# A change to a kernel

A Trainium2 kernel in Tile for eight cores. Each change is traced through the code before it is run; then its result is given, and at the end why.

## The inputs

From the reference program:

~~~python
kernel_name = 'mk_prb_d1_jaxref_r4_6976b7'
~~~

The reference program's inputs, by name, type and shape, before any split over the cores:

~~~text
L0_attn_x: bfloat16 [4, 2048, 256]
L0_attn_Wq: bfloat16 [256, 1024]
L0_attn_Wk: bfloat16 [256, 1024]
L0_attn_Wv: bfloat16 [256, 512]
L0_attn_conv_q: bfloat16 [1024, 4]
L0_attn_conv_k: bfloat16 [1024, 4]
L0_attn_conv_v: bfloat16 [512, 4]
L0_attn_Wb: bfloat16 [256, 8]
L0_attn_Wa: bfloat16 [256, 8]
L0_attn_A_log: bfloat16 [8]
L0_attn_dt_bias: bfloat16 [8]
L0_attn_Wg: bfloat16 [256, 512]
L0_attn_norm_w: bfloat16 [64]
L0_attn_Wo: bfloat16 [512, 256]
L0_ffn_Wg: bfloat16 [256, 8]
L0_ffn_W1: bfloat16 [8, 256, 512]
L0_ffn_b1: bfloat16 [8, 512]
L0_ffn_W2: bfloat16 [8, 512, 256]
L0_ffn_b2: bfloat16 [8, 256]
~~~

## The kernel

This version passes the check below.

~~~python
import concourse.bass as bass
import concourse.tile as tile
from concourse import mybir
from concourse.kernels.custom_comms.mesh import tile_mesh_allgather_device
F32 = mybir.dt.float32
BF16 = mybir.dt.bfloat16
F16 = mybir.dt.float16
I32 = mybir.dt.int32
AF = mybir.ActivationFunctionType
OP = mybir.AluOpType
AX = mybir.AxisListType
P = 128
NT = 16
NG = 4
H = 4
DV = 64
E = 4
NE = 8
OWN = 8
NS = 23
LEVELS = (2, 4, 8, 16, 32, 64)
def input_shard_spec():
    b = ("core_a", "core_b")
    return {
        "L0_attn_x": (b, None, None),
        "L0_attn_Wq": (None, "hbm"),
        "L0_attn_Wk": (None, "hbm"),
        "L0_attn_Wv": (None, "hbm"),
        "L0_attn_conv_q": ("hbm", None),
        "L0_attn_conv_k": ("hbm", None),
        "L0_attn_conv_v": ("hbm", None),
        "L0_attn_Wb": (None, "hbm"),
        "L0_attn_Wa": (None, "hbm"),
        "L0_attn_A_log": ("hbm",),
        "L0_attn_dt_bias": ("hbm",),
        "L0_attn_Wg": (None, "hbm"),
        "L0_attn_Wo": ("hbm", None),
    }
def bc(ap, axis, n):
    a = ap.unsqueeze(axis)
    shape = list(a.shape)
    shape[axis] = n
    return a.to_broadcast(shape)
def kernel(tc, ins, outs):
    nc = tc.nc
    ins = {k: v[tuple(slice(None) for _ in v.shape)] for k, v in ins.items()}
    out = outs[0]
    V, S, G, PE = nc.vector, nc.scalar, nc.gpsimd, nc.tensor
    x_d = ins["L0_attn_x"]
    pid = V.partition_id()
    own0 = V.snap((pid % 2) * OWN)
    half0 = V.snap(pid % 2)
    from contextlib import ExitStack
    with ExitStack() as st:
        cst = st.enter_context(tc.sbuf_pool(name="cst", bufs=1))
        wk = st.enter_context(tc.sbuf_pool(name="wk", bufs=2))
        ps = st.enter_context(tc.psum_pool(name="ps", bufs=1))
        late = st.enter_context(tc.sbuf_pool(name="late", bufs=1))
        wsrc_cm = tc.sbuf_pool(name="wsrc", bufs=1)
        wsrc = wsrc_cm.__enter__()
        setup_cm = tc.sbuf_pool(name="setup", bufs=1)
        su = setup_cm.__enter__()
        def psum(tag, shape, dt=F32, bufs=2):
            return ps.tile(shape, dt, name=tag, tag=tag, bufs=bufs)
        x2 = cst.tile([P, 2, NT, 256], BF16, name="x2", tag="x2")
        x_sb, xn_all = x2[:, 0], x2[:, 1]
        xr = x_d[0].rearrange("(n p) d -> p n d", p=P)
        for g in range(NG):
            (nc.sync if g % 2 == 0 else nc.scalar).dma_start(
                out=x_sb[:, 4 * g:4 * g + 4, :], in_=xr[:, 4 * g:4 * g + 4, :])
        wsm = cst.tile([P, 2, 16], BF16, name="wsm")
        for i, (nm, c0, c1) in enumerate((("L0_ffn_Wg", 0, 8), ("L0_attn_Wb", 8, 12), ("L0_attn_Wa", 12, 16))):
            nc.sync.dma_start(out=wsm[:, :, c0:c1], in_=ins[nm].rearrange("(k p) c -> p k c", p=P))
        alog = cst.tile([P, H], BF16, name="alog")
        nc.sync.dma_start(out=alog[:], in_=ins["L0_attn_A_log"].partition_broadcast(P))
        dtb = cst.tile([P, H], BF16, name="dtb")
        nc.sync.dma_start(out=dtb[:], in_=ins["L0_attn_dt_bias"].partition_broadcast(P))
        cw = cst.tile([P, 2, H, 4], BF16, name="cw")
        wkq = cst.tile([P, 2, 2, 512], BF16, name="wkq")
        for w, nm in enumerate("kq"):
            nc.scalar.dma_start(out=cw[:, w], in_=ins["L0_attn_conv_" + nm].rearrange("(h p) j -> p h j", p=P))
            nc.scalar.dma_start(out=wkq[:, w], in_=ins["L0_attn_W" + nm].rearrange("(k p) c -> p k c", p=P))
        wrawv = wsrc.tile([P, 2, 256], BF16, name="wrawv")
        cwbv = wsrc.tile([P, 256, 4], BF16, name="cwbv")
        nc.scalar.dma_start(out=wrawv[:], in_=ins["L0_attn_Wv"].rearrange("(k p) c -> p k c", p=P))
        nc.scalar.dma_start(out=cwbv[:], in_=ins["L0_attn_conv_v"].partition_broadcast(P))
        b1 = cst.tile([P, 512], BF16, name="b1")
        V.memset(b1[:], 0.0)
        nc.sync.dma_start(out=b1[0:NE, :], in_=ins["L0_ffn_b1"])
        dram = st.enter_context(tc.tile_pool(name="dram", bufs=1, space=bass.MemoryType.DRAM))
        xn_d = dram.tile([OWN * P, 256], BF16, name="xn_d")
        y_d = dram.tile([NS * P, 256], BF16, name="y_d")
        wg = cst.tile([P, 2, 256], BF16, name="wg")
        nc.sync.dma_start(out=wg[:], in_=ins["L0_attn_Wg"].rearrange("(k p) c -> p k c", p=P))
        wo_raw = su.tile([P, 2, 256], BF16, name="wo_raw")
        nc.sync.dma_start(out=wo_raw[:], in_=ins["L0_attn_Wo"].rearrange("(k p) c -> p k c", p=P))
        nw = cst.tile([P, 1], BF16, name="nw")
        for r in range(2):
            nc.sync.dma_start(out=nw[64 * r:64 * r + 64, :], in_=ins["L0_attn_norm_w"].unsqueeze(1))
        b2 = cst.tile([P, 256], BF16, name="b2")
        V.memset(b2[:], 0.0)
        nc.sync.dma_start(out=b2[0:NE, :], in_=ins["L0_ffn_b2"])
        i32f = cst.tile([P, P], F32, name="i32f")
        G.memset(i32f[:], 0.0)
        G.affine_select(out=i32f[:], in_=i32f[:], compare_op=OP.not_equal, fill=1.0, base=0,
                        pattern=[[-1, P]], channel_multiplier=1)
        ib = cst.tile([P, P], BF16, name="ib")
        G.tensor_copy(ib[:], i32f[:])
        ih = cst.tile([P, P], F16, name="ih")
        G.tensor_copy(ih[:], i32f[:])
        u128 = cst.tile([P, P], F32, name="u128")
        G.memset(u128[:], 1.0)
        G.affine_select(out=u128[:], in_=u128[:], compare_op=OP.is_ge, fill=0.0, base=0,
                        pattern=[[1, P]], channel_multiplier=-1)
        ones32 = cst.tile([P, P], F32, name="ones32")
        G.memset(ones32[:], 1.0)
        onesb = cst.tile([P, P], BF16, name="onesb")
        G.memset(onesb[:], 1.0)
        rev8 = cst.tile([P, 8], F32, name="rev8")
        for e in range(8):
            G.memset(rev8[:, e:e + 1], 8.0 - e)
        negm = cst.tile([P, P], BF16, name="negm")
        G.memset(negm[:], 0.0)
        G.affine_select(out=negm[:], in_=negm[:], compare_op=OP.is_ge, fill=-1e30, base=0,
                        pattern=[[1, P]], channel_multiplier=-1)
        us = cst.tile([P, P], BF16, name="us")
        G.memset(us[:], 1.0)
        G.affine_select(out=us[:], in_=us[:], compare_op=OP.is_ge, fill=0.0, base=-1,
                        pattern=[[1, P]], channel_multiplier=-1)
        iok = cst.tile([P, NS], F32, name="iok")
        G.iota(iok[:], pattern=[[1, NS]], base=0, channel_multiplier=0, allow_small_or_imprecise_dtypes=True)
        ior = cst.tile([P, P], F32, name="ior")
        G.iota(ior[:], pattern=[[1, P]], base=0, channel_multiplier=0, allow_small_or_imprecise_dtypes=True)
        iot = cst.tile([P, OWN], F32, name="iot")
        G.iota(iot[:], pattern=[[P, OWN]], base=0, channel_multiplier=1, allow_small_or_imprecise_dtypes=True)
        iop = cst.tile([P, 1], F32, name="iop")
        G.iota(iop[:], pattern=[[0, 1]], base=0, channel_multiplier=1, allow_small_or_imprecise_dtypes=True)
        alt = cst.tile([P, 3], F32, name="alt")
        G.memset(alt[:], 1.0)
        G.memset(alt[:, 1:2], 0.0)
        sel = cst.tile([96, 32], BF16, name="sel")
        G.tensor_tensor(sel[:], ib[0:96, 0:32], ib[0:96, 32:64], OP.add)
        G.tensor_tensor(sel[:], sel[:], ib[0:96, 64:96], OP.add)
        dg = cst.tile([P, 2, H, 4, P], BF16, name="dg")
        for w in range(2):
            G.tensor_tensor(dg[:, w].rearrange("p h j c -> p (h j) c"), bc(ib[:], 1, 16),
                            bc(cw[:, w].rearrange("p h j -> p (h j)"), 2, P), OP.mult)
        wfv = cst.tile([P, 2, 4, 256], BF16, name="wfv")
        for k in range(2):
            for j in range(4):
                G.tensor_tensor(wfv[:, k, j, :], wrawv[:, k, :], cwbv[:, :, j], OP.mult)
        def rsqrt(pool, xin, shape, tagp, iters=3):
            it = pool.tile(shape, I32, name=tagp + "i", tag=tagp + "i")
            y = pool.tile(shape, F32, name=tagp + "y", tag=tagp + "y")
            t = pool.tile(shape, F32, name=tagp + "t", tag=tagp + "t")
            V.tensor_scalar(it[:], xin.bitcast(I32), 1, None, OP.logical_shift_right)
            V.tensor_scalar(y[:].bitcast(I32), it[:], -1.0, float(0x5F3759DF), OP.mult, OP.add)
            for _ in range(iters):
                V.tensor_tensor(t[:], y[:], y[:], OP.mult)
                V.scalar_tensor_tensor(t[:], xin, -0.5, t[:], OP.mult, OP.mult)
                V.scalar_tensor_tensor(y[:], t[:], 1.5, y[:], OP.add, OP.mult)
            return y
        mv = cst.tile([P, NT, 2], F32, name="mv")
        xnT = cst.tile([P, 2, 3 + NT * P], BF16, name="xnT")
        G.memset(xnT[:, :, 0:3], 0.0)
        sm_ps = psum("pA", [P, NT, 16])
        for t in range(NT):
            bs = wk.tile([P, 6], F32, name="bs", bufs=4)
            V.bn_stats(bs[:], x_sb[:, t, :])
            V.bn_aggr(mv[:, t, :], bs[:])
        ve = su.tile([P, NT], F32, name="ve")
        V.tensor_scalar(ve[:], mv[:, :, 1], 1e-5, None, OP.add)
        rstd = rsqrt(cst, ve[:], [P, NT], "ln")
        nmr = su.tile([P, NT], F32, name="nmr")
        V.scalar_tensor_tensor(nmr[:], mv[:, :, 0], -1.0, rstd[:], OP.mult, OP.mult)
        for g in range(NG):
            xT = su.tile([P, 2, 512], BF16, name="xT", bufs=3)
            for k in range(2):
                pt = psum("pB", [P, 512], BF16)
                for i in range(4):
                    t = 4 * g + i
                    PE.transpose(pt[:, i * P:(i + 1) * P], x_sb[:, t, k * P:(k + 1) * P], ib[:])
                S.activation(xT[:, k, :], pt[:], AF.Copy)
            for i in range(4):
                t = 4 * g + i
                for k in range(2):
                    PE.matmul(sm_ps[:, t, :], xT[:, k, i * P:(i + 1) * P], wsm[:, k, :], start=(k == 0), stop=(k == 1))
        cs_ps = psum("pB", [P, 16])
        for k in range(2):
            PE.matmul(cs_ps[:], onesb[:], wsm[:, k, :], start=(k == 0), stop=(k == 1))
        csum = cst.tile([P, 16], F32, name="csum")
        V.tensor_copy(csum[:], cs_ps[:])
        z = cst.tile([P, NT, 16], F32, name="z")
        tmp = su.tile([P, NT, 16], F32, name="ztmp")
        V.tensor_tensor(tmp[:], bc(mv[:, :, 0], 2, 16), bc(csum[:], 1, NT), OP.mult)
        V.tensor_tensor(z[:], sm_ps[:], tmp[:], OP.subtract)
        V.tensor_tensor(z[:], z[:], bc(rstd[:], 2, 16), OP.mult)
        for g in range(NG):
            xns = []
            for i in range(4):
                t = 4 * g + i
                xn = xn_all[:, t, :]
                if i % 2 == 0:
                    V.tensor_scalar(xn, x_sb[:, t, :], mv[:, t, 0:1], rstd[:, t:t + 1], OP.subtract, OP.mult)
                else:
                    S.activation(xn, x_sb[:, t, :], AF.Identity, bias=nmr[:, t:t + 1], scale=rstd[:, t:t + 1])
                xns.append(xn)
            for k in range(2):
                pt = psum("pC", [P, 512], BF16, bufs=3)
                for i in range(4):
                    PE.transpose(pt[:, i * P:(i + 1) * P], xn_all[:, 4 * g + i, k * P:(k + 1) * P], ib[:])
                dst = xnT[:, k, 3 + g * 512:3 + (g + 1) * 512]
                if k == 0:
                    V.tensor_copy(dst, pt[:])
                else:
                    S.activation(dst, pt[:], AF.Copy)
        xo = late.tile([P, OWN, 256], BF16, name="xo", tag="kq", bufs=3)
        V.tensor_copy(xo[:], xn_all[:, bass.ds(own0, OWN), :])
        nc.sync.dma_start(out=xn_d[:].rearrange("(n p) d -> p n d", p=P), in_=xo[:])
        gate_acts = []
        def sm(name, shape=None, pool=None):
            return (pool or su).tile(shape or [P, NT, H], F32, name=name)
        ab = sm("ab")
        V.scalar_tensor_tensor(ab[:], z[:, :, 8:12], -1.0, z[:, :, 8:12], OP.mult, OP.min)
        eb = sm("eb")
        S.activation(eb[:], ab[:], AF.Exp)
        nb = sm("nb")
        V.scalar_tensor_tensor(nb[:], z[:, :, 8:12], 0.0, eb[:], OP.is_ge, OP.max)
        V.tensor_scalar(eb[:], eb[:], 1.0, None, OP.add)
        V.reciprocal(eb[:], eb[:])
        beta = cst.tile([P, NT, H], F32, name="beta")
        V.tensor_tensor(beta[:], nb[:], eb[:], OP.mult)
        u = sm("u")
        V.tensor_tensor(u[:], z[:, :, 12:16], bc(dtb[:], 1, NT), OP.add)
        au = sm("au")
        V.scalar_tensor_tensor(au[:], u[:], -1.0, u[:], OP.mult, OP.min)
        yy = sm("yy")
        S.activation(yy[:], au[:], AF.Exp)
        ea = sm("ea", [P, H])
        S.activation(ea[:], alog[:], AF.Exp)
        ww = sm("ww")
        V.tensor_scalar(ww[:], yy[:], 1.0, None, OP.add)
        ln = sm("ln")
        gate_acts.append(S.activation(ln[:], ww[:], AF.Ln))
        wm = sm("wm")
        V.tensor_scalar(wm[:], ww[:], -1.0, None, OP.add)
        isz = sm("isz")
        V.tensor_scalar(isz[:], wm[:], 0.0, None, OP.is_equal)
        V.tensor_tensor(wm[:], wm[:], isz[:], OP.add)
        V.tensor_tensor(ln[:], ln[:], isz[:], OP.add)
        V.reciprocal(wm[:], wm[:])
        V.tensor_tensor(ln[:], ln[:], wm[:], OP.mult)
        V.tensor_tensor(ln[:], ln[:], yy[:], OP.mult)
        V.scalar_tensor_tensor(ln[:], u[:], 0.0, ln[:], OP.max, OP.add)
        gg = cst.tile([P, NT, H], F32, name="gg")
        V.scalar_tensor_tensor(gg[:], ln[:], -1.0, bc(ea[:], 1, NT), OP.mult, OP.mult)
        ggf = gg[:].rearrange("p n h -> p (n h)")
        gc_ps = psum("pB", [P, 64])
        PE.matmul(gc_ps[:], u128[:], ggf, start=True, stop=True)
        gcum = cst.tile([P, 64], F32, name="gcum")
        V.tensor_copy(gcum[:], gc_ps[:])
        ngc = cst.tile([P, 64], F32, name="ngc")
        V.tensor_scalar(ngc[:], gcum[:], -1.0, None, OP.mult)
        l = su.tile([P, OWN, NE], F32, name="l")
        V.tensor_copy(l[:], z[:, bass.ds(own0, OWN), 0:NE])
        def first_onehot(lv, tagp):
            m = sm(tagp + "m", [P, OWN])
            V.tensor_reduce(m[:], lv, AX.X, OP.max)
            eq = sm(tagp + "eq", [P, OWN, NE])
            V.tensor_tensor(eq[:], lv, bc(m[:], 2, NE), OP.is_equal)
            V.tensor_tensor(eq[:], eq[:], bc(rev8[:], 1, OWN), OP.mult)
            mx = sm(tagp + "mx", [P, OWN])
            V.tensor_reduce(mx[:], eq[:], AX.X, OP.max)
            V.tensor_tensor(eq[:], eq[:], bc(mx[:], 2, NE), OP.is_equal)
            return m, eq
        ma, oh1 = first_onehot(l[:], "r1")
        l2 = sm("l2", [P, OWN, NE])
        V.scalar_tensor_tensor(l2[:], oh1[:], -1e30, l[:], OP.mult, OP.add)
        mb, oh2 = first_onehot(l2[:], "r2")
        apad = su.tile([P, 2 * OWN, NE], BF16, name="apad")
        G.memset(apad[:, 0:OWN, :], 0.0)
        V.tensor_tensor(apad[:, OWN:, :], oh1[:], oh2[:], OP.add)
        rk_ps = psum("pB", [P, OWN, NE])
        PE.matmul(rk_ps[:], us[:], apad[:, OWN:, :], start=True, stop=False)
        for sh in range(1, OWN):
            PE.matmul(rk_ps[:], onesb[:], apad[:, OWN - sh:2 * OWN - sh, :], start=False, stop=(sh == OWN - 1))
        ct_ps = psum("pB", [P, NE])
        for n in range(OWN):
            PE.matmul(ct_ps[:], onesb[:], apad[:, OWN + n, :], start=(n == 0), stop=(n == OWN - 1))
        cti = su.tile([P, NE], I32, name="cti")
        V.tensor_scalar(cti[:], ct_ps[:], 127.0, None, OP.add)
        V.tensor_scalar(cti[:], cti[:], 7, None, OP.logical_shift_right)
        pre = [su.tile([P, 2 * NE], F32, name="pre%d" % i) for i in range(4)]
        for t in pre:
            G.memset(t[:, 0:NE], 0.0)
        V.tensor_copy(pre[0][:, NE:], cti[:])
        for i, sh in enumerate((1, 2, 4)):
            V.tensor_tensor(pre[i + 1][:, NE:], pre[i][:, NE:], pre[i][:, NE - sh:2 * NE - sh], OP.add)
        ends_ = pre[3][:, NE:]
        base = pre[3][:, NE - 1:2 * NE - 1]
        slot = sm("slot", [P, OWN, NE])
        V.scalar_tensor_tensor(slot[:], bc(base, 1, OWN), float(P), rk_ps[:], OP.mult, OP.add)
        idx = []
        slf = su.tile([P, 2, OWN], F32, name="slf")
        for i, oh in enumerate((oh1, oh2)):
            V.tensor_tensor(oh[:], oh[:], slot[:], OP.mult)
            V.tensor_reduce(slf[:, i, :], oh[:], AX.X, OP.add)
        sli = cst.tile([P, 2, OWN], mybir.dt.uint32, name="sli")
        V.tensor_copy(sli[:], slf[:])
        row = su.tile([P, 2 * OWN], mybir.dt.uint32, name="row")
        til = su.tile([P, 2 * OWN], mybir.dt.uint32, name="til")
        slv = sli[:].rearrange("p i n -> p (i n)")
        V.tensor_scalar(row[:], slv, P - 1, None, OP.bitwise_and)
        V.tensor_scalar(til[:], slv, 7, None, OP.logical_shift_right)
        rowf = su.tile([P, 2 * OWN], F32, name="rowf")
        V.tensor_copy(rowf[:], row[:])
        tilf = su.tile([P, 2, OWN], F32, name="tilf")
        V.tensor_copy(tilf[:].rearrange("p i n -> p (i n)"), til[:])
        ohp = su.tile([P, 2 * OWN, P], F16, name="ohp")
        V.tensor_tensor(ohp[:], bc(rowf[:], 2, P), bc(ior[:], 1, 2 * OWN), OP.is_equal)
        ohk = su.tile([P, 2, OWN, NS], F16, name="ohk")
        for i in range(2):
            V.tensor_tensor(ohk[:, i], bc(tilf[:, i], 2, NS), bc(iok[:], 1, OWN), OP.is_equal)
            V.tensor_tensor(ohk[:, i], ohk[:, i], bc(iot[:], 2, NS), OP.mult)
        tk_ps = psum("pB", [P, NS])
        for x in range(2 * OWN):
            PE.matmul(tk_ps[:], ohp[:, x, :], ohk[:, x // OWN, x % OWN, :], start=(x == 0), stop=(x == 2 * OWN - 1))
        tok = cst.tile([P, NS], mybir.dt.uint32, name="tok")
        V.tensor_copy(tok[:], tk_ps[:])
        cmp_ = su.tile([P, NS, NE], F32, name="cmp_")
        V.tensor_tensor(cmp_[:], bc(ends_, 1, NS), bc(iok[:], 2, NE), OP.is_le)
        eidf = su.tile([P, NS], F32, name="eidf")
        V.tensor_reduce(eidf[:], cmp_[:], AX.X, OP.add)
        V.tensor_scalar(eidf[:], eidf[:], float(NE - 1), None, OP.min)
        eid = cst.tile([1, NS], I32, name="eid")
        V.tensor_copy(eid[:], eidf[0:1, :])
        eoh = cst.tile([P, NS], BF16, name="eoh")
        V.tensor_scalar(eoh[:], eidf[:], iop[:], None, OP.is_equal)
        own = cst.tile([P, 2], F32, name="own")
        V.tensor_copy(own[:], alt[:, bass.ds(half0, 2)])
        F = cst.tile([P, OWN, 256], BF16, name="F")
        V.tensor_copy(F[:], x_sb[:, bass.ds(own0, OWN), :])
        lm = cst.tile([P, len(LEVELS), 64], F32, name="lm")
        G.memset(lm[:], -1.0)
        for li, s in enumerate(LEVELS):
            v = lm[:, li, :].rearrange("p (m c) -> p m c", c=s)
            G.affine_select(out=v, in_=v, compare_op=OP.is_ge, fill=0.0, base=0,
                            pattern=[[-2 * s, 64 // s], [0, s]], channel_multiplier=1)
            G.affine_select(out=v, in_=v, compare_op=OP.is_ge, fill=0.0, base=s - 1,
                            pattern=[[2 * s, 64 // s], [0, s]], channel_multiplier=-1)
            G.affine_select(out=v, in_=v, compare_op=OP.not_equal, fill=1.0, base=-s,
                            pattern=[[-2 * s, 64 // s], [-1, s]], channel_multiplier=1)
        m1f = su.tile([P, 64, 2], F32, name="m1f")
        G.memset(m1f[:], 0.0)
        G.affine_select(out=m1f[:, :, 0:1], in_=m1f[:, :, 0:1], compare_op=OP.not_equal, fill=-1.0, base=-1,
                        pattern=[[-2, 64], [0, 1]], channel_multiplier=1)
        G.affine_select(out=m1f[:], in_=m1f[:], compare_op=OP.not_equal, fill=1.0, base=0,
                        pattern=[[-2, 64], [-1, 2]], channel_multiplier=1)
        m1 = cst.tile([P, P], F16, name="m1")
        G.tensor_copy(m1[:], m1f[:].rearrange("p a b -> p (a b)"))
        wo = cst.tile([P, 2, 256], BF16, name="wo")
        nwf = cst.tile([P, 1], F32, name="nwf")
        V.tensor_copy(nwf[:], nw[:])
        V.tensor_scalar(wo[:], wo_raw[:], nwf[:], None, OP.mult)
        NP = NT // 2
        d_phase = [True]
        pairs = {}
        S0 = wk.tile([P, H, DV], F32, name="Sd")
        G.memset(S0[:], 0.0)
        Sb0 = wk.tile([P, H, DV], BF16, name="Sb")
        G.memset(Sb0[:], 0.0)
        state = {"Sd": S0, "Sb": Sb0}
        silu_after = list(gate_acts)
        silus = []
        def silu(out_, in_):
            with ExitStack() as es:
                for a in silu_after:
                    es.enter_context(tc.issue_after(a.ins))
                silus.append(S.activation(out_, in_, AF.Silu))
        def proj_steps(p):
            d = pairs.setdefault(p, {})
            t0 = p * 256
            steps = []
            def alloc():
                d["kq"] = late.tile([P, H, 2, 256], BF16, name="kq", tag="kq", bufs=3)
                d["vg"] = late.tile([P, 2, 2, 256], BF16, name="vg", bufs=5)
                d["sq"] = late.tile([P, H, 2, 256], BF16, name="sq", bufs=1)
            def qk(h):
                def f():
                    if h == 0:
                        alloc()
                        pT = d["pT"] = late.tile([P, H, 2, 259], BF16, name="pT", bufs=2)
                        if p == 0:
                            G.memset(pT[:, :, :, 0:3], 0.0)
                        else:
                            G.tensor_copy(pT[:, :, :, 0:3], pairs[p - 1]["pT"][:, :, :, 256:259])
                    pT = d["pT"]
                    pp = psum("pA", [P, 2, 256])
                    for w in range(2):
                        for k in range(2):
                            PE.matmul(pp[:, w, :], wkq[:, w, k, h * P:(h + 1) * P],
                                      xnT[:, k, t0 + 3:t0 + 259], start=(k == 0), stop=(k == 1))
                    S.activation(pT[:, h, :, 3:259], pp[:], AF.Copy)
                return f
            def cv_(h):
                def f():
                    pT = d["pT"]
                    cp = psum("pA", [P, 2, 256])
                    for w in range(2):
                        for j in range(4):
                            PE.matmul(cp[:, w, :], dg[:, w, h, j, :], pT[:, h, w, j:j + 256],
                                      start=(j == 0), stop=(j == 3))
                    silu(d["kq"][:, h], cp[:])
                    if h % 2 == 0:
                        V.tensor_tensor(d["sq"][:, h], d["kq"][:, h], d["kq"][:, h], OP.mult)
                    else:
                        S.activation(d["sq"][:, h], d["kq"][:, h], AF.Square)
                return f
            def vgs(i):
                def f():
                    a0 = t0 + i * P
                    pp = psum("pA", [P, 2, 256])
                    n = 0
                    for k in range(2):
                        for j in range(4):
                            PE.matmul(pp[:, 0, :], xnT[:, k, a0 + j:a0 + j + P], wfv[:, k, j, :],
                                      start=(n == 0), stop=(n == 7))
                            n += 1
                    for k in range(2):
                        PE.matmul(pp[:, 1, :], xnT[:, k, a0 + 3:a0 + 3 + P], wg[:, k, :], start=(k == 0), stop=(k == 1))
                    silu(d["vg"][:, i], pp[:])
                return f
            def norms():
                sl = slice(2 * p, 2 * p + 2)
                ss_ps = psum("pB", [P, 2, H, 2])
                for h in range(H):
                    for i in range(2):
                        for w in range(2):
                            PE.matmul(ss_ps[:, i, h, w:w + 1], d["sq"][:, h, w, i * P:(i + 1) * P], onesb[:, 0:1],
                                      start=True, stop=True)
                ss = wk.tile([P, 2, H, 2], F32, name="ss")
                V.tensor_scalar(ss[:], ss_ps[:], 1e-6, None, OP.add)
                rn = rsqrt(wk, ss[:], [P, 2, H, 2], "rn", 2)
                rk = rn[:, :, :, 0]
                d["rkc"] = wk.tile([P, 2, H], F32, name="rkc", bufs=3)
                V.tensor_copy(d["rkc"][:], rk)
                d["bk"] = wk.tile([P, 2, H], F32, name="bk", bufs=3)
                V.tensor_tensor(d["bk"][:], rk, beta[:, sl, :], OP.mult)
                d["nbe"] = wk.tile([P, 2, H], F32, name="nbe", bufs=4)
                V.scalar_tensor_tensor(d["nbe"][:], d["bk"][:], -1.0, eG[:, sl, :], OP.mult, OP.mult)
                d["rkd"] = wk.tile([P, 2, H], F32, name="rkd", bufs=4)
                V.tensor_tensor(d["rkd"][:], rk, eD[:, sl, :], OP.mult)
                d["sq_"] = wk.tile([P, 2, H], F32, name="sq_", bufs=6)
                V.tensor_scalar(d["sq_"][:], rn[:, :, :, 1], float(128 ** -0.5), None, OP.mult)
                d["sqq"] = wk.tile([P, 2, H], F32, name="sqq", bufs=6)
                V.scalar_tensor_tensor(d["sqq"][:], d["sq_"][:], 1.0 / 64, d["sq_"][:], OP.mult, OP.mult)
                d["cv"] = late.tile([P, 2, H, DV], BF16, name="cv", bufs=3)
                V.tensor_tensor(d["cv"][:], d["vg"][:, :, 0, :].rearrange("p n (h d) -> p n h d", h=H),
                                bc(beta[:, sl, :], 3, DV), OP.mult)
            steps += [qk(0), qk(1), cv_(0), cv_(1), qk(2), qk(3), cv_(2), cv_(3), vgs(0), vgs(1)]
            steps.append(norms)
            return steps
        def gram_steps(p):
            d = pairs[p]
            def start():
                kp = psum("pB", [P, 2, H, P], BF16)
                for i in range(2):
                    for h in range(H):
                        PE.transpose(kp[:, i, h, :], d["kq"][:, h, 0, i * P:(i + 1) * P], ib[:])
                d["kt"] = late.tile([P, 2, H, P], BF16, name="kt", bufs=3)
                S.activation(d["kt"][:], kp[:], AF.Copy)
                d["mp"] = late.tile([P, 2, H, 2, P], F16, name="mp", tag="mp", bufs=3)
                d["M"] = late.tile([P, 2, H, P], F16, name="M", bufs=2)
                d["T"] = late.tile([P, 2, H, P], F16, name="T", bufs=2)
                d["Vt"] = late.tile([P, 2, H, P], F16, name="Vt", bufs=3)
            def gram(i, hh):
                def f():
                    cs = slice(i * P, (i + 1) * P)
                    gp = psum("pC", [P, 2, 2, P], bufs=3)
                    for h2 in range(2):
                        h = 2 * hh + h2
                        PE.matmul(gp[:, h2], d["kq"][:, h, 0, cs], d["kq"][:, h, :, cs], start=True, stop=True)
                    for h2 in range(2):
                        h = 2 * hh + h2
                        V.scalar_tensor_tensor(d["mp"][:, i, h], gp[:, h2], d["rkc"][:, i, h:h + 1],
                                               bc(D[:, 2 * p + i, h, :], 1, 2), OP.mult, OP.mult)
                return f
            def nstep(i):
                def f():
                    ap_ = psum("pC", [P, H, P], bufs=3)
                    for h in range(H):
                        PE.matmul(ap_[:, h, :], d["mp"][:, i, h, 0, :], ih[:], start=True, stop=True)
                    M, T = d["M"], d["T"]
                    V.tensor_tensor(M[:, i], ap_[:], bc(d["bk"][:, i, :], 2, P), OP.mult)
                    G.affine_select(out=M[:, i], in_=M[:, i], compare_op=OP.not_equal, fill=1.0, base=0,
                                    pattern=[[0, H], [-1, P]], channel_multiplier=1)
                    V.tensor_tensor(T[:, i], M[:, i], bc(m1[:], 1, H), OP.mult)
                return f
            def vstep(i):
                def f():
                    vp = psum("pC", [P, H, P], bufs=3)
                    for h in range(H):
                        PE.matmul(vp[:, h, :], d["T"][:, i, h, :], ih[:], start=True, stop=True)
                    S.activation(d["Vt"][:, i], vp[:], AF.Copy)
                return f
            return [start] + [gram(i, hh) for i in range(2) for hh in range(2)] + \
                [nstep(0), nstep(1), vstep(0), vstep(1)]
        def inv_steps(p, i0=0, ni=2):
            d = pairs[p]
            steps = []
            def lv(ap, s):
                return ap.rearrange("p (m r c) -> p m r c", r=2, c=s)
            nx = ni * H
            c = {}
            def ystep(li, s):
                def f():
                    yp = psum("pC", [P, nx, 64], bufs=3)
                    for x in range(nx):
                        i, h = i0 + x // H, x % H
                        PE.matmul(yp[:, x, :].rearrange("p (m c) -> p m c", c=s), d["M"][:, i, h, :],
                                  lv(d["Vt"][:, i, h, :], s)[:, :, 1, :], start=True, stop=True)
                    c["Y"] = wk.tile([P, nx, 64], F16, name="Y%d" % ni)
                    V.tensor_tensor(c["Y"][:], yp[:], bc(lm[:, li, :], 1, nx), OP.mult)
                return f
            def wstep(li, s):
                def f():
                    wp = psum("pC", [P, nx, 64], bufs=3)
                    for x in range(nx):
                        i, h = i0 + x // H, x % H
                        PE.matmul(wp[:, x, :], d["T"][:, i, h, :], c["Y"][:, x, :], start=True, stop=True)
                    odd = d["Vt"][:, i0:i0 + ni].rearrange("p i h (m r c) -> p (i h m) r c", r=2, c=s)[:, :, 1, :]
                    S.activation(odd, wp[:].rearrange("p x (m c) -> p (x m) c", c=s), AF.Copy)
                return f
            def tstep(li, s):
                def f():
                    tp = psum("pC", [P, nx, 64], bufs=3)
                    for x in range(nx):
                        i, h = i0 + x // H, x % H
                        PE.matmul(tp[:, x, :].rearrange("p (m c) -> p m c", c=s), d["Vt"][:, i, h, :],
                                  lv(ih[:], s)[:, :, 0, :], start=True, stop=True)
                    ev = d["T"][:, i0:i0 + ni].rearrange("p i h (m r c) -> p (i h m) r c", r=2, c=s)[:, :, 0, :]
                    tv = tp[:].rearrange("p x (m c) -> p (x m) c", c=s)
                    S.activation(ev, tv, AF.Copy)
                return f
            for li, s in enumerate(LEVELS):
                steps.append(ystep(li, s))
                steps.append(wstep(li, s))
                if s < 64:
                    steps.append(tstep(li, s))
            return steps
        def chain_steps(p):
            d = pairs[p]
            steps = []
            def one(i):
                n = 2 * p + i
                cs = slice(i * P, (i + 1) * P)
                c = {}
                def s1():
                    if i == 0:
                        d["o4"] = late2.tile([P, 2, H, DV], F32, name="o4", bufs=4)
                    kqp = psum("pD", [P, 2, H, DV], bufs=1)
                    for w in range(2):
                        for h in range(H):
                            PE.matmul(kqp[:, w, h, :], d["kq"][:, h, w, cs], state["Sb"][:, h, :], start=True, stop=True)
                    rt = wk.tile([P, H, DV], F32, name="rt", bufs=1)
                    V.tensor_tensor(rt[:], kqp[:, 0], bc(d["nbe"][:, i, :], 2, DV), OP.mult)
                    c["R"] = wk.tile([P, H, DV], BF16, name="R")
                    V.tensor_tensor(c["R"][:], rt[:], d["cv"][:, i], OP.add)
                    c["oq"] = wk.tile([P, H, DV], F32, name="oq", bufs=1)
                    V.tensor_tensor(c["oq"][:], kqp[:, 1], bc(eG[:, n, :], 2, DV), OP.mult)
                def s2():
                    up = psum("pD", [P, H, DV], bufs=1)
                    for h in range(H):
                        PE.matmul(up[:, h, :], d["Vt"][:, i, h, :], c["R"][:, h, :], start=True, stop=True)
                    if n < NT - 1:
                        c["U2"] = wk.tile([P, H, DV], BF16, name="U2")
                        V.tensor_tensor(c["U2"][:], up[:], bc(d["rkd"][:, i, :], 2, DV), OP.mult)
                    c["U"] = wk.tile([P, H, DV], BF16, name="U")
                    S.activation(c["U"][:], up[:], AF.Copy)
                def s3():
                    so = psum("pD", [P, 2, H, DV], bufs=1)
                    if n < NT - 1:
                        for h in range(H):
                            PE.matmul(so[:, 0, h, :], d["kt"][:, i, h, :], c["U2"][:, h, :], start=True, stop=True)
                        Sb = wk.tile([P, H, DV], BF16, name="Sb")
                        V.tensor_tensor(Sb[:], so[:, 0], state["Sd"][:], OP.add)
                        if n < NT - 2:
                            S32 = wk.tile([P, H, DV], F32, name="S32")
                            V.tensor_tensor(S32[:], so[:, 0], state["Sd"][:], OP.add)
                            Sd = wk.tile([P, H, DV], F32, name="Sd")
                            G.tensor_tensor(Sd[:], S32[:], bc(dec[:, n + 1, :], 2, DV), OP.mult)
                            state["Sd"] = Sd
                        state["Sb"] = Sb
                    for h in range(H):
                        PE.matmul(so[:, 1, h, :], d["mp"][:, i, h, 1, :], c["U"][:, h, :], start=True, stop=True)
                    V.tensor_tensor(d["o4"][:, i], c["oq"][:], so[:, 1], OP.add)
                return [s1, s2, s3]
            return [one(0), one(1)]
        def out_steps(p, i0=0, ni=2):
            d = pairs[p]
            c = {}
            last = ni == 1
            def o1():
                o4 = d["o4"][:, i0:i0 + ni].rearrange("p n h d -> p (n h) d")
                eng = V if last else G
                o2 = late2.tile([P, ni * H, DV], F32, name="o2")
                eng.tensor_tensor(o2[:], o4, o4, OP.mult)
                gt = late2.tile([P, ni * H, DV], F32, name="gt", bufs=1)
                G.tensor_tensor(gt[:].rearrange("p (n h) d -> p n (h d)", n=ni),
                                d["o4"][:, i0:i0 + ni].rearrange("p n h d -> p n (h d)"), d["vg"][:, i0:i0 + ni, 1, :], OP.mult)
                os_ = wk.tile([P, ni * H], F32, name="os_")
                V.tensor_reduce(os_[:], o2[:], AX.X, OP.add)
                sqf = d["sq_"][:, i0:i0 + ni].rearrange("p n h -> p (n h)")
                va = wk.tile([P, ni * H], F32, name="va")
                V.tensor_tensor(va[:], d["sqq"][:, i0:i0 + ni].rearrange("p n h -> p (n h)"), os_[:], OP.mult)
                V.tensor_scalar(va[:], va[:], 1e-5, None, OP.add)
                yv = rsqrt(wk, va[:], [P, ni * H], "on", 2)
                fv = wk.tile([P, ni * H], F32, name="fv")
                V.tensor_tensor(fv[:], yv[:], sqf, OP.mult)
                c["og"] = late2.tile([P, ni, 256], BF16, name="og", bufs=2)
                V.tensor_tensor(c["og"][:].rearrange("p n (h d) -> p (n h) d", h=H), gt[:], bc(fv[:], 2, DV), OP.mult)
            def o2_():
                pt = psum("pB", [P, ni, 2, P], BF16)
                for i in range(ni):
                    for k in range(2):
                        PE.transpose(pt[:, i, k, :], c["og"][:, i, k * P:(k + 1) * P], ib[:])
                ot = late2.tile([P, ni, 2, P], BF16, name="ot", bufs=2)
                S.activation(ot[:], pt[:], AF.Copy)
                if i0 == 0:
                    d["part"] = late2.tile([P, 2, 256], BF16, name="part", bufs=2)
                part = d["part"]
                pp = psum("pB", [P, ni, 256])
                for i in range(ni):
                    n = 2 * p + i0 + i
                    for k in range(2):
                        PE.matmul(pp[:, i, :], ot[:, i, k, :], wo[:, k, :], start=(k == 0), stop=(k == 1))
                o = (2 * p + i0) % OWN
                V.scalar_tensor_tensor(part[:, i0:i0 + ni, :], F[:, o:o + ni, :], own[:, p // 4:p // 4 + 1], pp[:],
                                       OP.mult, OP.add)
            def exch():
                if last:
                    every = late.tile([P, 8, 256], BF16, name="everyl", tag="mp", bufs=3)
                else:
                    every = late2.tile([P, 8, 512], BF16, name="every")
                tile_mesh_allgather_device(tc, every[:], d["part"][:, i0:i0 + ni].rearrange("p n d -> p (n d)"),
                                           "R p f -> S p R f", replica_groups=[list(range(8))])
                n0 = 2 * p + i0
                for b in range(4):
                    res = late2.tile([P, ni, 256], BF16, name="res", bufs=3)
                    eng = V if p >= NP - 2 else G
                    eng.tensor_tensor(res[:].rearrange("p n d -> p (n d)"), every[:, 2 * b, :], every[:, 2 * b + 1, :], OP.add)
                    q = nc.scalar if last and b >= 2 else nc.sync
                    q.dma_start(out=out[b].rearrange("(n p) d -> p n d", p=P)[:, n0:n0 + ni, :], in_=res[:])
            return [o1, o2_, exch]
        def ffn_steps():
            steps = []
            xgs = {}
            ys = {}
            def load(q):
                def f():
                    nk = min(4, NS - 4 * q)
                    xg = late.tile([P, 4, 256], BF16, name="xg", bufs=2)
                    for i in range(nk):
                        G.indirect_dma_start(xg[:, i, :], None, xn_d[:],
                                             bass.IndirectOffsetOnAxis(ap=tok[:, 4 * q + i:4 * q + i + 1], axis=0))
                    pt = psum("pB", [P, 4, 2, P], BF16)
                    for i in range(nk):
                        for k in range(2):
                            PE.transpose(pt[:, i, k, :], xg[:, i, k * P:(k + 1) * P], ib[:])
                    xgs[q] = late.tile([P, 4, 2, P], BF16, name="xgT", bufs=2)
                    if d_phase[0]:
                        V.tensor_copy(xgs[q][:, 0:nk], pt[:, 0:nk])
                    else:
                        S.activation(xgs[q][:, 0:nk], pt[:, 0:nk], AF.Copy)
                return f
            def tile_(k):
                def f():
                    xt = xgs[k // 4][:, k % 4]
                    e = nc.sync.value_load(eid[0:1, k:k + 1], min_val=0, max_val=NE - 1)
                    w1 = late.tile([P, 2, 512], BF16, name="w1", bufs=4)
                    nc.sync.dma_start(out=w1[:], in_=ins["L0_ffn_W1"][bass.ds(e, 1)].rearrange("e (k p) c -> p (e k) c", p=P))
                    w2 = late.tile([P, 4, 256], BF16, name="w2", bufs=4)
                    nc.sync.dma_start(out=w2[:], in_=ins["L0_ffn_W2"][bass.ds(e, 1)].rearrange("e (k p) c -> p (e k) c", p=P))
                    oh = eoh[:, k:k + 1].to_broadcast([P, P])
                    hp = psum("pA", [P, 4, P])
                    for m in range(4):
                        for kc in range(2):
                            PE.matmul(hp[:, m, :], w1[:, kc, m * P:(m + 1) * P], xt[:, kc, :],
                                      start=(kc == 0), stop=False)
                        PE.matmul(hp[:, m, :], b1[:, m * P:(m + 1) * P], oh, start=False, stop=True)
                    hT = late.tile([P, 4, P], BF16, name="hT", bufs=3)
                    if d_phase[0]:
                        V.tensor_scalar(hT[:], hp[:], 0.0, None, OP.max)
                    else:
                        S.activation(hT[:], hp[:], AF.Relu)
                    if k % 2 == 0:
                        ys[k // 2] = (psum("pB", [P, 2, 256]), late.tile([P, 2, 256], BF16, name="ysb", bufs=2))
                    yp, ysb = ys[k // 2]
                    for m in range(4):
                        PE.matmul(yp[:, k % 2, :], hT[:, m, :], w2[:, m, :], start=(m == 0), stop=False)
                    PE.matmul(yp[:, k % 2, :], oh, b2[:], start=False, stop=True)
                    if k % 2 == 1 or k == NS - 1:
                        n_ = k % 2 + 1
                        if d_phase[0]:
                            V.tensor_copy(ysb[:, 0:n_], yp[:, 0:n_])
                        else:
                            S.activation(ysb[:, 0:n_], yp[:, 0:n_], AF.Copy)
                        r0 = (k - k % 2) * P
                        nc.sync.dma_start(out=y_d[r0:r0 + n_ * P, :].rearrange("(k p) d -> p k d", p=P), in_=ysb[:, 0:n_])
                return f
            def comb(n):
                def f():
                    acc = late.tile([P, 256], F32, name="acc", bufs=1)
                    for i, w in enumerate((sc1, sc2)):
                        src, dst = (F[:, n, :], acc[:]) if i == 0 else (acc[:], F[:, n, :])
                        yg = late.tile([P, 256], BF16, name="yg", bufs=4)
                        G.indirect_dma_start(yg[:], None, y_d[:], bass.IndirectOffsetOnAxis(ap=sli[:, i, n:n + 1], axis=0))
                        V.scalar_tensor_tensor(dst, yg[:], w[:, n:n + 1], src, OP.mult, OP.add)
                return f
            for k in range(NS):
                if k % 4 == 0:
                    steps.append(load(k // 4))
                steps.append(tile_(k))
            return steps, [comb(n) for n in range(OWN)]
        URG = 300
        def merge(*lists, urgent=0):
            pos = []
            for li, l in enumerate(lists):
                for i, f in enumerate(l):
                    pos.append(((i + 0.5) / len(l), li, i, f))
            for _, li, _, f in sorted(pos, key=lambda v: v[:3]):
                if li < urgent:
                    with tc.high_priority(offset=URG):
                        f()
                else:
                    f()
        p0 = proj_steps(0)
        merge(p0[:-1])
        with ExitStack() as es:
            for a in silus:
                es.enter_context(tc.issue_after(a.ins))
            gt_ps = psum("pB", [P, 64])
            PE.matmul(gt_ps[:], ones32[:], ggf, start=True, stop=True)
            eG = cst.tile([P, NT, H], F32, name="eG")
            S.activation(eG[:].rearrange("p n h -> p (n h)"), gcum[:], AF.Exp)
            dec = cst.tile([P, NT, H], F32, name="dec")
            S.activation(dec[:].rearrange("p n h -> p (n h)"), gt_ps[:], AF.Exp)
            ed_t = sm("ed_t", [P, 64])
            V.tensor_tensor(ed_t[:], gt_ps[:], gcum[:], OP.subtract)
            V.tensor_scalar(ed_t[:], ed_t[:], 0.0, None, OP.min)
            eD = cst.tile([P, NT, H], F32, name="eD")
            S.activation(eD[:].rearrange("p n h -> p (n h)"), ed_t[:], AF.Exp)
            dl = sm("dl", [P, OWN])
            V.tensor_tensor(dl[:], mb[:], ma[:], OP.subtract)
            e2 = sm("e2", [P, OWN])
            S.activation(e2[:], dl[:], AF.Exp)
            s1 = sm("s1", [P, OWN])
            V.tensor_scalar(s1[:], e2[:], 1.0, None, OP.add)
            sc1 = cst.tile([P, OWN], F32, name="sc1")
            V.reciprocal(sc1[:], s1[:])
            sc2 = cst.tile([P, OWN], F32, name="sc2")
            V.tensor_tensor(sc2[:], e2[:], sc1[:], OP.mult)
        p0[-1]()
        D = cst.tile([P, NT, H, P], F16, name="D", tag="x2")
        d_acts = []
        parts_ = []
        def d_half(half):
            g3 = su.tile([P, 3, 32], F32, name="g3", bufs=2)
            V.tensor_copy(g3[:], bc(ggf[:, 32 * half:32 * half + 32], 1, 3))
            gt_ = psum("pD", [96, P], bufs=1)
            PE.matmul(gt_[:], g3[:].rearrange("p r c -> p (r c)"), u128[:], start=True, stop=True)
            parts = su.tile([96, P], BF16, name="parts", bufs=2)
            rem = su.tile([96, P], F32, name="rem", bufs=2)
            V.tensor_copy(parts[:], gt_[:])
            V.tensor_tensor(rem[:], gt_[:], parts[:], OP.subtract)
            for q in (32, 64):
                V.tensor_copy(parts[q:q + 32, :], rem[q:q + 32, :])
            V.tensor_tensor(rem[64:96, :], rem[64:96, :], parts[64:96, :], OP.subtract)
            V.tensor_copy(parts[64:96, :], rem[64:96, :])
            parts_.append(parts)
        def d_step(n):
            def f():
                dp = psum("pC", [P, H, P], bufs=3) if n < 4 else psum("pD", [P, H, P], bufs=1) if n % 2 else psum("pB", [P, H, P])
                for h in range(H):
                    c = 4 * (n % 8) + h
                    PE.matmul(dp[:, h, :], sel[:, c:c + 1].to_broadcast([96, P]), parts_[n // 8][:], start=True, stop=False)
                    PE.matmul(dp[:, h, :], ib[:], negm[:], start=False, stop=True)
                for h in range(H):
                    with ExitStack() as es:
                        for a in silus[:6]:
                            es.enter_context(tc.issue_after(a.ins))
                        d_acts.append(S.activation(D[:, n, h, :], dp[:, h, :], AF.Exp,
                                                   bias=ngc[:, 4 * n + h:4 * n + h + 1]))
            return f
        d_half(0)
        d_half(1)
        merge([d_step(n) for n in range(4)])
        ffn, combs = ffn_steps()
        merge([d_step(n) for n in range(4, NT)], gram_steps(0), ffn[:6], urgent=1)
        silu_after[:] = d_acts
        setup_cm.__exit__(None, None, None)
        wsrc_cm.__exit__(None, None, None)
        late2 = st.enter_context(tc.sbuf_pool(name="late2", bufs=1))
        d_phase[0] = False
        share = [ffn[6:15], ffn[15:22], ffn[22:], combs]
        outs_after = {3: (0, 1), 4: (2, 3), 5: (4,), 6: (5,)}
        for s in range(NP - 1):
            f = share[s] if s < len(share) else []
            urgent = [inv_steps(s)]
            if s >= 1:
                c0, c1 = chain_steps(s - 1)
                urgent.append(c0 + c1)
            merge(*urgent, proj_steps(s + 1) + gram_steps(s + 1), f, urgent=len(urgent))
            for p in outs_after.get(s, ()):
                merge(out_steps(p))
        p = NP - 1
        c0, c1 = chain_steps(p - 1)
        merge(inv_steps(p, 0, 1), inv_steps(p, 1, 1), c0 + c1, urgent=3)
        c0, c1 = chain_steps(p)
        merge(c0, urgent=1)
        merge(c1, out_steps(p - 1), urgent=1)
        merge(out_steps(p, 0, 1))
        merge(out_steps(p, 1, 1))
~~~

## The check

Each version is built for the chip and then run in the instruction-level simulator with its race detector on. The run must end, and the outputs must be finite and agree with the reference within bounds. A version can fail by a data race, a semaphore race, a deadlock, NaN or inf, wrong values, a read of memory that it has not written, or a refusal by the build. The simulator fills memory that was never written with NaN and refuses most reads of bytes that still belong to an earlier tile. Tile gives a tile its slot at its first write; tiles of one tag take their slots in the order in which the code first writes them, while other ready work may be reordered; a deadlock over slots is found when the kernel is built.

## Change 1, to the kernel above

~~~diff
--- before.py
+++ after.py
@@ -803,19 +803,23 @@
         late2 = st.enter_context(tc.sbuf_pool(name="late2", bufs=1))
         d_phase[0] = False
         share = [ffn[6:15], ffn[15:22], ffn[22:], combs]
-        outs_after = {3: (0, 1), 4: (2, 3), 5: (4,), 6: (5,)}
-        for s in range(NP - 1):
+        outs_after = {3: (0, 1), 4: (2, 3), 5: (4,)}
+        for s in range(NP - 2):
             f = share[s] if s < len(share) else []
             urgent = [inv_steps(s)]
             if s >= 1:
                 c0, c1 = chain_steps(s - 1)
                 urgent.append(c0 + c1)
-            merge(*urgent, proj_steps(s + 1) + gram_steps(s + 1), f, urgent=len(urgent))
+            more = proj_steps(s + 2) if s == NP - 3 else []
+            merge(*urgent, proj_steps(s + 1) + gram_steps(s + 1) + more, f, urgent=len(urgent))
             for p in outs_after.get(s, ()):
                 merge(out_steps(p))
         p = NP - 1
+        c0, c1 = chain_steps(p - 2)
+        pairwise = [f for two in zip(inv_steps(p, 0, 1), inv_steps(p, 1, 1)) for f in two]
+        merge(inv_steps(p - 1, 0, 1), inv_steps(p - 1, 1, 1), c0 + c1, gram_steps(p) + pairwise, urgent=4)
         c0, c1 = chain_steps(p - 1)
-        merge(inv_steps(p, 0, 1), inv_steps(p, 1, 1), c0 + c1, urgent=3)
+        merge(c0 + c1, out_steps(p - 2), urgent=1)
         c0, c1 = chain_steps(p)
         merge(c0, urgent=1)
         merge(c1, out_steps(p - 1), urgent=1)
~~~

### Trace

1. Hunks in order.
 - `outs_after` loses the entry for 6.
 - The loop runs s = 0..5.
 - At s = 5, `more` adds `proj_steps(7)` (tags kq, vg, sq, pT, cv, pA, pB).
 - The tail merges `inv_steps(6,0,1)`, `inv_steps(6,1,1)`, chain(5) and `gram_steps(7) + pairwise`, all urgent (pC, pD, pB, and the Y1 tiles from `"Y%d" % ni`).
 - A new merge follows: chain(6) with out(5).

2. Are names defined in time? `proj_steps(7)` at s = 5 creates `pairs[7]`, so the tail's `gram_steps(p)` and `inv_steps(p, ...)` find it. `d["M"]`, `d["T"]` and `d["Vt"]` are fetched when a step runs, after `start` in the same list. `share` is guarded by `s < len(share)`. Every pair still gets one proj, gram, inv, chain and out. Nothing is read before it is written.

3. Do the longer-lived tiles fit their slots?
 - kq has 3: kq7 takes the slot of pair 4. Its last reader is s1 of the second half in chain(4), position 3.5/6 = 0.58. proj(7) starts at index 20 of 31, 0.66, so the reader comes first.
 - vg has 5: pairs 3..7, and out(3) was issued at s = 4.
 - cv has 3: cv7 is written by `norms` at 30.5/31, after chain(4) has read cv4.
 - mp, kt and Vt have 3: pairs 5, 6, 7. M and T have 2: pairs 6 and 7, with inv(5) done at s = 5.
 - sq_ and sqq have 6: pairs 2..7. nbe and rkd have 4: pairs 4..7. o4 has 4, with out(3) already issued.
 No cycle appears in these.

4. Does Y1 survive four inversion streams? `c["Y"] = wk.tile([P, nx, 64], F16, name="Y%d" % ni)` comes from `wk`, `bufs=2`. Previously two Y1 streams ran; now (6,0), (6,1), (7,0) and (7,1) share two slots. Each Y is written from `yp` (pC, 3 slots) and freed only after its `wstep` matmuls, which first write a `wp` of the same tag pC.

5. Code order by the numbers. Each inv list has 5*3 + 2 = 17 steps. The mixed list has 9 gram steps plus 34, so 43. Scaled by 43, step i of a pair-6 stream stands at 43(i+0.5)/17, and entry m of the mixed list at m+0.5.
 - First pair-7 level: y6 (i=3) at 8.85; y70, y71 at 9.5, 10.5; w6 (i=4) at 11.38; w70 at 11.5. Here w60 and w61 precede w70. Y70 and Y71 wait holding two pC slots, the third serves w60 then w61, and both Y slots come free. This level passes.
 - A middle level: y6 (i=9) at 24.03 and w6 at 26.56. y70 is at 21.5 and w70 at 23.5; the next y70 is at 27.5. No overlap of the bad kind.
 - Last level, li = 5: y60, y61 (i=15) at 43*15.5/17 = 39.21; y70 (m=39) at 39.5; y71 at 40.5; w70 (m=41) at 41.5; w60, w61 (i=16) at 43*16.5/17 = 41.74; w71 at 42.5.

6. Consequence at the last level. Y1's order of first writes is Y60, Y61, Y70, Y71. Y60 and Y61 fill the two slots, and Y70 needs Y60 released, which needs the w60 matmuls. pC's order is y60, y61, y70, y71, w70, w60, w61. The `wp` of w60 may be first written only after that of w70. But w70's matmul reads `c["Y"][:, x, :]`, which is Y70.

7. Could reordering escape? The cycle is Y70 → release of Y60 → w60 → w70's turn in pC → Y70. Both tags take first writes in code order, so other ready work cannot pass w60 ahead of w70. Chain(5) uses pD and supplies neither slot. The common priority of `urgent=4` does not alter the order inside a tag. The cycle stands on every schedule.

8. Remaining places: merging chain(6) with out(5), then chain(7) with out(6), keeps the state order through `state["Sb"]` and `state["Sd"]`. `part` and `every` are allocated in pair order as before. No other fault is found there.

9. Weighing: the only fault found is the slot cycle between Y1 (2 slots) and pC at s = 64 of the merged tail inversion. It does not depend on timing and would be met while the kernel is built, before any value is computed. The forecast is a deadlock.

Verdict before the run: it deadlocks (chance of passing: 6 in 100).

### Result

The version deadlocked.

~~~text
concourse.bass_interp.DeadlockException: Deadlock detected!
Tile Y1_5515 (needed by I-5516, InstTensorTensor from kernel.py::523) is waiting for a slot of tag 'Y1' (without tag= or offset=, a tile's tag is its name) of pool 'wk' (bufs=2); all of that tag's slots are held by Y1_5501, Y1_5508.
If the tiles on a line above must be live at the same time, raise bufs= for their tag or give some of them another tag.
Core 0, ins I-5540, InstMatmult from kernel.py::530 deadlocked waiting for instruction I-5516, InstTensorTensor from kernel.py::523 to complete in instruction I-5540
Core 0, ins I-5541, InstMatmult from kernel.py::530 deadlocked waiting for instruction I-5516, InstTensorTensor from kernel.py::523 to complete in instruction I-5541
Core 0, ins I-5541, InstMatmult from kernel.py::530 deadlocked waiting for instruction I-5540, InstMatmult from kernel.py::530 to start in instruction I-5541
Core 0, ins I-5542, InstMatmult from kernel.py::530 deadlocked waiting for instruction I-5540, InstMatmult from kernel.py::530 to start in instruction I-5542
Core 0, ins I-5543, InstMatmult from kernel.py::530 deadlocked waiting for instruction I-5542, I
~~~

## Trying a fix

Step 6 names the right pair of tags but another level. Recounted ids put the stall earlier. The code order is y60, y61 (16.44), y71 (16.5), w70 (17.5), `s3` (17.92), w71 (18.5), w60 (18.97). A `ystep` takes 7 ids, so 5501, 5508 and 5515 are Y60, Y61 and Y71. After I-5516, w70 takes 6 ids and `s3` 16, so I-5540 and I-5541 belong to w71. Y71 needs Y60 or Y61 released; w60 and w61 do that, but come behind w71 in pC, and w71 reads Y71. The tail merge line starts this. The message is cut after that. Pair 7 needs its own two slots; tag Y2 is idle then, so no space is added, and the last level is cured too.

~~~diff
--- before.py
+++ after.py
@@ -520,5 +520,5 @@
                         PE.matmul(yp[:, x, :].rearrange("p (m c) -> p m c", c=s), d["M"][:, i, h, :],
                                   lv(d["Vt"][:, i, h, :], s)[:, :, 1, :], start=True, stop=True)
-                    c["Y"] = wk.tile([P, nx, 64], F16, name="Y%d" % ni)
+                    c["Y"] = wk.tile([P, nx, 64], F16, name="Y%d" % ni, tag="Y2" if p == NP - 1 else "Y%d" % ni)
                     V.tensor_tensor(c["Y"][:], yp[:], bc(lm[:, li, :], 1, nx), OP.mult)
                 return f
~~~

Each tag then serves two streams with two slots, and each stream's `wstep` precedes its next `ystep`, so every awaited release stands earlier in code order. Every pC tile is written and read within one step. The Y2 slots hold 1024 bytes per partition against 512 needed, so the pool does not grow. A hidden second fault in the longer-lived pair 7 tiles remains possible, but the recounted kq, vg, cv, mp and Vt slots suffice, so a pass is likely. Chance of passing: 88 in 100.

The patched version passed the check.

The run confirms that separate slots for pair 7 let the build finish and the check pass; that it also passes on a chip is not shown, as the patched version was not run there. The patch cures the fault and gives up no overlap of the four streams. "Each tag then serves two streams" holds for the merged tail only: before it, Y2 serves the two-chunk inversions. The code shows no other place to mend.

## Why change 1 failed

The rule that decides is the one printed with the check: tiles of one tag are first written in the order in which the code writes them. It binds Y1 and pC together, so w60 cannot take its `wp` ahead of w71's, although its own data are ready.

Before the change the only users of Y1 were the two single-chunk streams of the last pair. Each stream's `wstep` comes before its next `ystep`, so two slots were enough, and every release that a Y1 tile waited for stood earlier in the code.

On a chip. The build stops while the instructions are being ordered, so no program exists and nothing reaches a chip.

The trace in hindsight. The forecast of a deadlock was right, and so was the pair of tags, but the cycle that stopped the build was placed at the wrong level.

Step 9 is false where it says "the only fault found is the slot cycle between Y1 (2 slots) and pC at s = 64" and takes that for what the build would meet. The build stopped earlier, with pair 7 at s = 4 and pair 6 at s = 8. Step 5 went from the first level (y70 at 9.5) to a middle level (21.5) and skipped y70 at 15.5.

The cycle of step 6 follows from the code as well, but the build did not get that far. There chain(5)'s last `s3`, at 39.42, falls between y61 (39.21) and y70 (39.5), which does not fit the even spacing of the ids in the message.

The failing run does not settle step 3's slot counts for kq, vg and cv; the patched version keeps them unchanged and passes.

To carry over. When more streams are merged over one tile tag, list the merged order at every level, and look for a consumer that stands, in a second tag whose first writes keep code order, ahead of the consumers that must free its own tile's slot.
